# Expert FFN: carry the normalised token in the sorted row, move the first-layer weight copy to the Vector engine, and split the blank-row semaphore by pass

A Trainium2 kernel in raw Bass, reviewed for correctness before it was run.

## The reference

~~~python
import numpy as np
import jax
import jax.numpy as jnp
def _softmax(x, axis=-1):
    return jax.nn.softmax(x, axis=axis)
def _gelu(x):
    return jax.nn.gelu(x, approximate=True)
def _silu(x):
    return jax.nn.silu(x)
def _sigmoid(x):
    return jax.nn.sigmoid(x)
def _layernorm(x, axis=-1, eps=1e-05):
    m = jnp.mean(x, axis=axis, keepdims=True)
    v = jnp.var(x, axis=axis, keepdims=True)
    return (x - m) / jnp.sqrt(v + eps)
def _scatter_add(tgt, idx, src, axis=0):
    return tgt.at[idx].add(src)
def _segment_sum(src, seg, n):
    return jax.ops.segment_sum(src, seg, n)
kernel_name = 'mk_macaron_d1_jaxref_r8_68ff08'
def setup_inputs(seed: int=0):
    np.random.seed(seed)
    _w = jnp.asarray
    def _L0_attn_setup():
        import jax, jax.numpy as jnp
        import numpy as np
        D_MODEL = 128
        N_HEADS = 16
        D_K = D_MODEL // N_HEADS
        THETA = 10000.0
        def _rope(x, pos):
            half = D_K // 2
            inv_freq = THETA ** (-jnp.arange(0, half, dtype=jnp.float32) * 2.0 / D_K)
            ang = pos[:, None].astype(jnp.float32) * inv_freq[None, :]
            cos, sin = (jnp.cos(ang), jnp.sin(ang))
            x1, x2 = (x[..., 0::2], x[..., 1::2])
            r1 = x1 * cos - x2 * sin
            r2 = x1 * sin + x2 * cos
            out = jnp.stack([r1, r2], axis=-1).reshape(x.shape)
            return out
        key = jax.random.key(seed)
        ks = jax.random.split(key, 5)
        b, s = (4, 256)
        sc = 1.0 / np.sqrt(D_MODEL)
        return {'x': jax.random.normal(ks[0], (b, s, D_MODEL), dtype=jnp.float32), 'Wq': jax.random.normal(ks[1], (D_MODEL, D_MODEL), dtype=jnp.float32) * sc, 'Wk': jax.random.normal(ks[2], (D_MODEL, D_MODEL), dtype=jnp.float32) * sc, 'Wv': jax.random.normal(ks[3], (D_MODEL, D_MODEL), dtype=jnp.float32) * sc, 'Wo': jax.random.normal(ks[4], (D_MODEL, D_MODEL), dtype=jnp.float32) * sc}
    _L0_attn_in = _L0_attn_setup()
    def _L0_ffn_setup():
        import jax, jax.numpy as jnp
        import numpy as np
        B, S, D, F, E = (4, 256, 128, 512, 8)
        LN_EPS = 1e-05
        key = jax.random.key(seed)
        ks = jax.random.split(key, 6)
        sc = 0.02
        return {'x': jax.random.normal(ks[0], (B, S, D), dtype=jnp.float32), 'Wr': jax.random.normal(ks[1], (D, E), dtype=jnp.float32) * sc, 'br': jnp.zeros((E,), jnp.float32), 'ln_g': jnp.ones((D,), jnp.float32), 'ln_b': jnp.zeros((D,), jnp.float32), 'W1': jax.random.normal(ks[2], (E, D, F), dtype=jnp.float32) * sc, 'b1': jnp.zeros((E, F), jnp.float32), 'W2': jax.random.normal(ks[3], (E, F, D), dtype=jnp.float32) * sc, 'b2': jnp.zeros((E, D), jnp.float32)}
    _L0_ffn_in = _L0_ffn_setup()
    _d = {'L0_attn_x': _L0_attn_in['x'], 'L0_attn_Wq': _L0_attn_in['Wq'], 'L0_attn_Wk': _L0_attn_in['Wk'], 'L0_attn_Wv': _L0_attn_in['Wv'], 'L0_attn_Wo': _L0_attn_in['Wo'], 'L0_ffn_Wr': _L0_ffn_in['Wr'], 'L0_ffn_br': _L0_ffn_in['br'], 'L0_ffn_ln_g': _L0_ffn_in['ln_g'], 'L0_ffn_ln_b': _L0_ffn_in['ln_b'], 'L0_ffn_W1': _L0_ffn_in['W1'], 'L0_ffn_b1': _L0_ffn_in['b1'], 'L0_ffn_W2': _L0_ffn_in['W2'], 'L0_ffn_b2': _L0_ffn_in['b2']}
    _x0 = _d['L0_attn_x']
    _d['L0_attn_x'] = jax.random.normal(jax.random.fold_in(jax.random.key(seed), 1), (4, 1024, 128), dtype=_x0.dtype)
    del _x0
    return _d
def reference(L0_attn_x, L0_attn_Wq, L0_attn_Wk, L0_attn_Wv, L0_attn_Wo, L0_ffn_Wr, L0_ffn_br, L0_ffn_ln_g, L0_ffn_ln_b, L0_ffn_W1, L0_ffn_b1, L0_ffn_W2, L0_ffn_b2):
    def _L0_attn_ref(x, Wq, Wk, Wv, Wo):
        import jax, jax.numpy as jnp
        import numpy as np
        D_MODEL = 128
        N_HEADS = 16
        D_K = D_MODEL // N_HEADS
        THETA = 10000.0
        def _rope(x, pos):
            half = D_K // 2
            inv_freq = THETA ** (-jnp.arange(0, half, dtype=jnp.float32) * 2.0 / D_K)
            ang = pos[:, None].astype(jnp.float32) * inv_freq[None, :]
            cos, sin = (jnp.cos(ang), jnp.sin(ang))
            x1, x2 = (x[..., 0::2], x[..., 1::2])
            r1 = x1 * cos - x2 * sin
            r2 = x1 * sin + x2 * cos
            out = jnp.stack([r1, r2], axis=-1).reshape(x.shape)
            return out
        b, s, _ = x.shape
        pos = jnp.arange(s)
        def split_heads(t):
            return t.reshape(b, s, N_HEADS, D_K).transpose(0, 2, 1, 3).reshape(b * N_HEADS, s, D_K)
        q = split_heads(x @ Wq.T)
        k = split_heads(x @ Wk.T)
        v = split_heads(x @ Wv.T)
        q = _rope(q, pos)
        k = _rope(k, pos)
        score = jnp.einsum('bqd,bkd->bqk', q, k)
        causal = jnp.tril(jnp.ones((s, s), dtype=bool))
        score = jnp.where(causal[None], score, -jnp.inf)
        attn = jax.nn.softmax(score / jnp.sqrt(jnp.float32(D_K)), axis=-1)
        out = jnp.einsum('bqk,bkd->bqd', attn, v)
        out = out.reshape(b, N_HEADS, s, D_K).transpose(0, 2, 1, 3).reshape(b, s, D_MODEL)
        return out @ Wo.T
    def _L0_ffn_ref(x, Wr, br, ln_g, ln_b, W1, b1, W2, b2):
        import jax, jax.numpy as jnp
        import numpy as np
        B, S, D, F, E = (4, 256, 128, 512, 8)
        LN_EPS = 1e-05
        tokens_shape = x.shape[:-1]
        xt = x.reshape(-1, x.shape[-1])
        router_logits = xt @ Wr + br
        router_probs = jax.nn.softmax(router_logits, axis=-1)
        gates = jnp.max(router_probs, axis=-1, keepdims=True)
        idx = jnp.argmax(router_probs, axis=-1)
        onehot = jax.nn.one_hot(idx, E, dtype=xt.dtype)
        mu = jnp.mean(xt, axis=-1, keepdims=True)
        var = jnp.mean(jnp.square(xt - mu), axis=-1, keepdims=True)
        xn = (xt - mu) * jax.lax.rsqrt(var + LN_EPS) * ln_g + ln_b
        h = jnp.einsum('te,td,edf->tf', onehot, xn, W1) + b1[idx]
        h = jax.nn.relu(h)
        y = jnp.einsum('te,tf,efd->td', onehot, h, W2) + b2[idx]
        y = y * gates
        return y.reshape(tokens_shape + (y.shape[-1],))
    x = L0_attn_x
    x = x + 0.5 * _L0_ffn_ref(_layernorm(x, axis=-1), L0_ffn_Wr, L0_ffn_br, L0_ffn_ln_g, L0_ffn_ln_b, L0_ffn_W1, L0_ffn_b1, L0_ffn_W2, L0_ffn_b2)
    x = x + _L0_attn_ref(_layernorm(x, axis=-1), L0_attn_Wq, L0_attn_Wk, L0_attn_Wv, L0_attn_Wo)
    x = x + 0.5 * _L0_ffn_ref(_layernorm(x, axis=-1), L0_ffn_Wr, L0_ffn_br, L0_ffn_ln_g, L0_ffn_ln_b, L0_ffn_W1, L0_ffn_b1, L0_ffn_W2, L0_ffn_b2)
    return x
_drawn_inputs = setup_inputs
def setup_inputs(seed=0):
    import zlib
    import numpy as np
    out = dict(_drawn_inputs(seed))
    spreads = {'L0_ffn_br': (0.0, 0.381),
     'L0_ffn_ln_g': (1.0, 0.6),
     'L0_ffn_ln_b': (0.0, 0.8),
     'L0_ffn_b1': (0.0, 0.8),
     'L0_ffn_b2': (0.0, 0.452)}
    factors = {'L0_ffn_Wr': 2.753, 'L0_ffn_W1': 4.869, 'L0_ffn_W2': 3.81}
    for name, (base, spread) in spreads.items():
        noise = np.random.default_rng([zlib.crc32(name.encode()), seed]).standard_normal(out[name].shape)
        drawn = base * np.exp(spread * noise) if base else spread * noise
        out[name] = jnp.asarray(drawn.astype(out[name].dtype))
    for name, factor in factors.items():
        out[name] = (out[name] * factor).astype(out[name].dtype)
    return out
~~~

## The kernel before

This version passed the check below.

Parts that the change does not touch are left out, as marked.

~~~python
from contextlib import ExitStack, contextmanager
import numpy as np
import concourse.bass as bass
from concourse import mybir
F32 = mybir.dt.float32
BF16 = mybir.dt.bfloat16
U32 = mybir.dt.uint32
I32 = mybir.dt.int32
ALU = mybir.AluOpType
ACT = mybir.ActivationFunctionType
AX = mybir.AxisListType
B, S, D = 4, 1024, 128
H, DK = 16, 8
E, F = 8, 512
P = 128
NT = B * S // P
TB = S // P
FB = F // P
NS = NT + E
EPS = 1e-5
SCALE = DK ** -0.5
NEG = -1e30
QH = 4
NST = B * H // QH
RW = QH * DK
KINDS = 3
PR = KINDS * KINDS * DK
MR = KINDS
CH = 512
NCH = S // CH
CB = CH // P
TW = D + 4
MEAN, SCALING, HALF_GATE, NUMBER = range(D, TW)
W1W, W2W = F + FB, FB * D + D
CLEAR = 8
LR = 8
RING = 3
CONST = {}
_at = 0
for _name, _width in (("ident", P), ("before", P), ("mask", P), ("ramp", E), ("full", NT),
                      ("tri", E * E), ("tile", NS), ("number", NT), ("pad", 1), ("cos", S), ("sin", S)):
    CONST[_name] = (_at, _at + _width)
    _at += _width
CONST_W = _at
def constants():
# ... lines 46 to 48 left out
    i = np.arange(P)
    put("ident", np.eye(P))
    put("before", i[:, None] < i[None, :])
    put("mask", np.where(i[None, :] <= i[:, None], 0.0, NEG))
    put("ramp", np.arange(E, 0, -1))
    put("full", P * np.arange(NT))
    put("tri", (np.arange(E)[None, :] < np.arange(E)[:, None]).reshape(1, -1))
    put("tile", np.arange(NS))
    put("number", P * np.arange(NT)[None, :] + i[:, None])
    put("pad", B * S + i[:, None])
# ... lines 59 to 64 left out
    return t
def ds(start, size):
    return bass.ds(start, size)
@contextmanager
def steps(eng, start, end, step):
    with eng.Fori(start // step, end // step) as i:
        yield i * step
# ... lines 72 to 84 left out
def build(nc, x, Wp, Wr, br, ln, Wb1, W2, b2, const, out):
    ctx = ExitStack()
    with ctx:
        def sb(name, shape, dt=F32):
            return ctx.enter_context(nc.sbuf_tensor(name, shape, dt))
        n = Kept()
        n.x, n.Wp, n.Wr, n.br, n.ln, n.Wb1, n.W2, n.b2, n.const = x, Wp, Wr, br, ln, Wb1, W2, b2, const
        n.tok = sb("tok", [P, NT, TW])
        n.cst = sb("cst", [P, CONST_W])
        n.identb = sb("identb", [P, P], BF16)
        n.beforeb = sb("beforeb", [P, P], BF16)
        n.maskb = sb("maskb", [P, P], BF16)
        n.onesb = sb("onesb", [P, P], BF16)
        n.wproj = sb("wproj", [P, 6, D])
        n.wr = sb("wr", [P, E])
        n.gb = sb("gb", [P, 2])
        n.brb = sb("brb", [P, E])
        n.w1 = sb("w1", [P, E, W1W])
        n.w2 = sb("w2", [P, E, W2W])
        n.blank = sb("blank", [P, CLEAR, TW])
        n.stats = sb("stats", [P, NT, 6])
        n.var = sb("var", [P, NT])
        n.rstd = sb("rstd", [P, NT])
        n.shared = sb("shared", [P, NT, D])
        n.vals = sb("vals", [P, NST, TB, RW])
        n.ks = [sb(f"ks{i}", [PR + MR, QH * S], BF16) for i in range(RING)]
        n.vs = [sb(f"vs{i}", [P, TB, QH, 32]) for i in range(RING)]
        def c(name, rows=P):
            return n.cst[0:rows, CONST[name][0]:CONST[name][1]]
        n.q_dram = nc.dram_tensor("q_split", (KINDS * DK, NCH, B * H, CH), BF16, kind="Internal").ap()
        n.k_dram = nc.dram_tensor("k_split", (KINDS * DK, B * H, S), BF16, kind="Internal").ap()
        n.sort_dram = [nc.dram_tensor(f"sorted{r}", (NS * P, TW), F32, kind="Internal").ap() for r in range(2)]
        n.x_dram = nc.dram_tensor("x_after_first", (B * S, D), F32, kind="Internal").ap()
        def sem(name):
            return ctx.enter_context(nc.semaphore(name))
        n.x_loaded = [sem(f"x_loaded{b}") for b in range(B)]
        n.table_loaded, n.router_loaded, n.weights_loaded = sem("table_loaded"), sem("router_loaded"), sem("weights_loaded")
        n.blank_ready, n.blanks_written, n.numbered = sem("blank_ready"), sem("blanks_written"), sem("numbered")
        n.ring_init = sem("ring_init")
        n.c = c
        setup(nc, n)
        ffn(nc, n, 0, n.x_dram)
        project(nc, n)
        attention(nc, n)
        output_projection(nc, n)
        ffn(nc, n, 1, out.rearrange("b s d -> (b s) d"))
HEAD_W = CONST["cos"][0]
def setup(nc, n):
    with ExitStack() as ctx:
        block = ctx.enter_context(nc.Block())
        def load_x(eng, b):
            eng.dma_start(n.tok[:, b * TB:(b + 1) * TB, 0:D],
                          n.x[b].rearrange("(n p) d -> p n d", p=P)).then_inc(n.x_loaded[b], 16)
        @block.sync
        def _(sp):
            load_x(sp, 0)
            load_x(sp, 2)
            sp.dma_start(n.cst[:, 0:HEAD_W], n.const[:, 0:HEAD_W]).then_inc(n.table_loaded, 16)
            sp.dma_start(n.w1[:, :, :], n.Wb1).then_inc(n.weights_loaded, 16)
            sp.dma_start(n.cst[:, HEAD_W:], n.const[:, HEAD_W:]).then_inc(n.weights_loaded, 16)
            sp.dma_start(n.wproj[:, :, :], n.Wp).then_inc(n.weights_loaded, 16)
# ... lines 146 to 155 left out
        def _(dve):
            nc.vector.memset(n.onesb[:, :], 1.0)
            nc.vector.memset(n.blank[:, :, :], 0.0)
LOADS = 5
def first_block_pool(nc, pool, n):
    pool.wait_ge(n.table_loaded, 16)
    nc.gpsimd.tensor_copy(n.tok[:, :, NUMBER].bitcast(U32), n.c("number")).then_inc(n.numbered, 1)
    nc.gpsimd.tensor_copy(n.blank[:, :, NUMBER].bitcast(U32),
                          n.c("pad").to_broadcast([P, CLEAR])).then_inc(n.blank_ready, 1)
    link = Chain(pool, n.ring_init)
    link(nc.gpsimd.tensor_copy(n.maskb[:, :], n.c("mask")))
    for r in range(RING):
        link(nc.gpsimd.memset(n.ks[r][64:PR + MR, :], 1.0))
        link(nc.gpsimd.memset(n.vs[r][:, :, :, DK + 1:], 0.0))
        link(nc.gpsimd.memset(n.vs[r][:, :, :, DK:DK + 1], 1.0))
def write_blanks(sp, n):
    sp.wait_ge(n.blank_ready, 1)
    for r in range(2):
        for k in range(NS // CLEAR):
            sp.dma_start(n.sort_dram[r][k * CLEAR * P:(k + 1) * CLEAR * P, :].rearrange("(a p) d -> p a d", p=P),
                         n.blank[:, :, :]).then_inc(n.blanks_written, 16)
    sp.wait_ge(n.blanks_written, 16 * 2 * (NS // CLEAR))
    sp.wait_ge(n.weights_loaded, 16 * LOADS)
def token_stats(nc, dve, n, stat_done, link, ready):
    for t in range(NT):
        if ready is not None and t % TB == 0:
            dve.wait_ge(ready[t // TB], 16)
        nc.vector.bn_stats(n.stats[:, t, :], n.tok[:, t, 0:D]).then_inc(stat_done, 1)
    dve.wait_ge(stat_done, NT)
    mean, var = n.tok[:, :, MEAN], n.var[:, :]
    even, odd, sq_even, sq_odd = (n.stats[:, :, k] for k in (1, 4, 2, 5))
    link(nc.vector.tensor_tensor(mean, even, odd, ALU.add))
    link(nc.vector.tensor_scalar(mean, mean, 0.5, None, ALU.mult))
    link(nc.vector.tensor_tensor(var, sq_even, sq_odd, ALU.add))
    link(nc.vector.tensor_tensor(even, even, odd, ALU.subtract))
    link(nc.vector.scalar_tensor_tensor(even, even, 0.25, even, ALU.mult, ALU.mult))
    link(nc.vector.scalar_tensor_tensor(var, var, 1.0 / D, even, ALU.mult, ALU.add))
def rsqrt(nc, dve, link, out, var, shifted, root, corr, square_ready, root_ready, turn):
    nc.vector.tensor_scalar(shifted[:, :], var, EPS, None, ALU.add).then_inc(square_ready, 1)
    dve.wait_ge(root_ready, turn)
    link(nc.vector.reciprocal(out[:, :], root[:, :]))
    link(nc.vector.tensor_tensor(corr[:, :], out[:, :], out[:, :], ALU.mult))
    link(nc.vector.tensor_tensor(corr[:, :], corr[:, :], shifted[:, :], ALU.mult))
    link(nc.vector.tensor_scalar(corr[:, :], corr[:, :], -0.5, 1.5, ALU.mult, ALU.add))
    link(nc.vector.tensor_tensor(out[:, :], out[:, :], corr[:, :], ALU.mult))
def root_of(nc, act, root, shifted, square_ready, root_ready, turn):
    act.wait_ge(square_ready, turn)
    nc.scalar.activation(root[:, :], shifted[:, :], ACT.Sqrt).then_inc(root_ready, 1)
def ffn(nc, n, r, target):
    NCHK = NT // 4
    outer = ExitStack()
    with outer:
        def sb(name, shape, dt=F32):
            return outer.enter_context(nc.sbuf_tensor(f"f{r}_{name}", shape, dt))
        pos = sb("pos", [P, NT], U32)
        tile_expert = sb("tile_expert", [1, NS], I32)
        small = [sb(f"small{i}", [P, NT]) for i in range(6)]
        lg = [sb(f"lg{i}", [P, NT, E]) for i in range(3)]
# ... lines 214 to 220 left out
        with ExitStack() as ctx:
            def sem(name):
                return ctx.enter_context(nc.semaphore(f"f{r}_{name}"))
            psT = [ctx.enter_context(nc.psum_tensor(f"f{r}_psT{i}", [P, 512], F32)) for i in range(2)]
            psL = ctx.enter_context(nc.psum_tensor(f"f{r}_psL", [P, NT, E], F32))
            psR = ctx.enter_context(nc.psum_tensor(f"f{r}_psR", [P, NT, E], F32))
            psC = ctx.enter_context(nc.psum_tensor(f"f{r}_psC", [P, E], F32))
# ... lines 228 to 233 left out
            pos_ready, scattered, tables_rounded = sem("pos_ready"), sem("scattered"), sem("tables_rounded")
            block = ctx.enter_context(nc.Block())
            @block.vector
            def _(dve):
                link = Chain(dve, chain)
                token_stats(nc, dve, n, stat_done, link, n.x_loaded if r == 0 else None)
                rstd_u, scale, inv_u, shift, root, corr = small
                rsqrt(nc, dve, link, n.rstd, n.var[:, :], shift, root, corr, square_ready, root_ready, 1)
                link(nc.vector.tensor_tensor(scale[:, :], n.rstd[:, :], n.rstd[:, :], ALU.mult))
                link(nc.vector.tensor_tensor(scale[:, :], scale[:, :], n.var[:, :], ALU.mult))
                rsqrt(nc, dve, link, rstd_u, scale[:, :], shift, root, corr, square_ready, root_ready, 2)
                link(nc.vector.tensor_tensor(inv_u[:, :], shift[:, :], rstd_u[:, :], ALU.mult))
                link(nc.vector.tensor_tensor(n.tok[:, :, SCALING], n.rstd[:, :], rstd_u[:, :], ALU.mult))
                for t in range(NT):
                    nc.vector.tensor_scalar(n.shared[:, t, :], n.tok[:, t, 0:D], n.tok[:, t, MEAN:MEAN + 1],
                                            n.tok[:, t, SCALING:SCALING + 1],
                                            ALU.subtract, ALU.mult).then_inc(normed, 1)
                logit, other, rank = lg
                dve.wait_ge(logits_done, NT)
                dve.wait_ge(n.table_loaded, 16)
                dve.wait_ge(n.router_loaded, 16 * 3)
                link(nc.vector.tensor_tensor(logit[:, :, :], psL[:, :, :],
                                             inv_u[:, :].unsqueeze(2).to_broadcast([P, NT, E]), ALU.mult))
                link(nc.vector.tensor_tensor(logit[:, :, :], logit[:, :, :],
                                             n.brb[:, :].unsqueeze(1).to_broadcast([P, NT, E]), ALU.add))
                top, pick = small[4], small[5]
                link(nc.vector.reduce_max(top[:, :], logit[:, :, :], AX.X))
                topb = top[:, :].unsqueeze(2).to_broadcast([P, NT, E])
                link(nc.vector.tensor_tensor(other[:, :, :], logit[:, :, :], topb, ALU.is_equal))
                rampb = n.c("ramp").unsqueeze(1).to_broadcast([P, NT, E])
                link(nc.vector.tensor_tensor(other[:, :, :], other[:, :, :], rampb, ALU.mult))
                link(nc.vector.reduce_max(pick[:, :], other[:, :, :], AX.X))
                nc.vector.tensor_tensor(onehot[:, :, :], pick[:, :].unsqueeze(2).to_broadcast([P, NT, E]),
                                        rampb, ALU.is_equal).then_inc(onehot_ready, 1)
                nc.vector.tensor_tensor(logit[:, :, :], logit[:, :, :], topb, ALU.subtract).then_inc(shifted, 1)
                dve.wait_ge(exp_done, 1)
                link(nc.vector.reduce_sum(top[:, :], logit[:, :, :], AX.X))
                link(nc.vector.reciprocal(top[:, :], top[:, :]))
                link(nc.vector.tensor_scalar(n.tok[:, :, HALF_GATE], top[:, :], 0.5, None, ALU.mult))
                dve.wait_ge(ranks_done, 2)
                link(nc.vector.tensor_copy(cnt[:, :], psC[:, :]))
# ... lines 275 to 295 left out
            def _(pe):
# ... lines 297 to 303 left out
                for g in range(NCHK):
                    if g >= 2:
                        pe.wait_ge(turned_copied, g - 1)
                    for k in range(4):
                        pe.wait_ge(normed, 4 * g + k + 1)
                        nc.tensor.transpose(psT[g % 2][:, k * P:(k + 1) * P], n.shared[:, 4 * g + k, :],
                                            n.c("ident")).then_inc(turned, 1)
                    if g >= 1:
                        router(g - 1)
# ... lines 313 to 320 left out
                for k in range(NT):
                    last = nc.tensor.matmul(psC[:, :], n.onesb[:, :], onehot[:, k, :],
                                            start=(k == 0), stop=(k == NT - 1))
                last.then_inc(ranks_done, 1)
            @block.scalar
            def _(act):
                act.wait_ge(n.table_loaded, 16)
                nc.scalar.activation(n.identb[:, :], n.c("ident"), ACT.Copy)
                nc.scalar.activation(n.beforeb[:, :], n.c("before"), ACT.Copy).then_inc(tables_rounded, 1)
                for turn in (1, 2):
# ... lines 331 to 334 left out
                        act.wait_ge(logits_done, 4 * (g - 1))
                    nc.scalar.activation(xT[g % 2][:, :], psT[g % 2][:, :], ACT.Copy).then_inc(turned_copied, 1)
                act.wait_ge(shifted, 1)
                nc.scalar.activation(lg[0][:, :, :], lg[0][:, :, :], ACT.Exp).then_inc(exp_done, 1)
            @block.gpsimd
            def _(pool):
                if r == 0:
                    first_block_pool(nc, pool, n)
                    pool.wait_ge(n.numbered, 1)
                pool.wait_ge(n.blanks_written, 16 * 2 * (NS // CLEAR))
                pool.wait_ge(pos_ready, 1)
                for t in range(NT):
                    pool.indirect_dma_start(
                        out=n.sort_dram[r][:, :],
                        out_offset=bass.IndirectOffsetOnAxis(ap=pos[:, t:t + 1], axis=0),
                        in_=n.tok[:, t, :], in_offset=None).then_inc(scattered, 16)
                pool.wait_ge(scattered, 16 * NT)
            if r == 0:
                @block.sync
                def _(sp):
                    write_blanks(sp, n)
        with ExitStack() as ctx:
            def sem(name):
                return ctx.enter_context(nc.semaphore(f"g{r}_{name}"))
            def psum(name, width):
                return ctx.enter_context(nc.psum_tensor(f"g{r}_{name}", [P, width], F32))
            def ring(name, count, width):
                return [ctx.enter_context(nc.sbuf_tensor(f"g{r}_{name}{i}", [P, width], F32)) for i in range(count)]
            row = ring("row", LR, TW)
            xn, xnT = ring("xn", 2, D), ring("xnT", 2, P)
            hid, hidT = ring("hid", 2, F), ring("hidT", 2, F)
            yb, ys = ring("yb", 2, D), ring("ys", 4, D)
            w1s, w2s = ring("w1s", 4, W1W), ring("w2s", 4, W2W)
            psX, psH, psY = ([psum(f"{k}{i}", w) for i in range(2)] for k, w in (("psX", P), ("psH", F), ("psY", D)))
            loaded = [sem(f"loaded{i}") for i in range(LR)]
            y_stored = [sem(f"y_stored{i}") for i in range(LR)]
            x_normed, x_turned, x_ready, w1_ready, w2_ready, h_done, h_biased, h_ready, y_done, y_biased, y_ready = (
                sem(k) for k in ("x_normed", "x_turned", "x_ready", "w1_ready", "w2_ready", "h_done", "h_biased",
                                 "h_ready", "y_done", "y_biased", "y_ready"))
            block = ctx.enter_context(nc.Block())
            def run(eng, step):
                for t in range(-2, LR):
                    step(t, t % LR)
                with steps(eng, LR, NS - LR, LR) as t:
                    for k in range(LR):
                        step(t + k, k)
                for t in range(NS - LR, NS + 3):
                    step(t, t % LR)
            def there(t):
                return not isinstance(t, int) or 0 <= t < NS
            def expert_of(eng, t):
                return eng.value_load(tile_expert[0:1, ds(t, 1)], min_val=0, max_val=E - 1)
            @block.sync
            def _(sp):
                def load(t, k):
                    if there(t):
                        wait(sp, y_stored[k], (t - k) * (16 // LR))
                        sp.dma_start(row[k][:, :], n.sort_dram[r][ds(t * P, P), :]).then_inc(loaded[k], 16)
                run(sp, load)
            @block.tensor
            def _(pe):
                def turn_x(t, k):
                    if there(t):
                        pe.wait_ge(x_normed, t + 1)
                        wait(pe, x_ready, t - 1)
                        nc.tensor.transpose(psX[k % 2][:, :], xn[k % 2][:, :], n.c("ident")).then_inc(x_turned, 1)
                def hidden(t, k):
                    if there(t):
                        pe.wait_ge(x_ready, t + 1)
                        pe.wait_ge(w1_ready, t + 1)
                        wait(pe, h_biased, t - 1)
                        for f in range(FB):
                            last = nc.tensor.matmul(psH[k % 2][:, f * P:(f + 1) * P], w1s[k % 4][:, f * P:(f + 1) * P],
                                                    xnT[k % 2][:, :], start=True, stop=True)
                        last.then_inc(h_done, 1)
                def result(t, k):
                    if there(t):
                        pe.wait_ge(h_ready, t + 1)
                        pe.wait_ge(w2_ready, t + 1)
                        wait(pe, y_biased, t - 1)
                        for f in range(FB):
                            last = nc.tensor.matmul(psY[k % 2][:, :], hidT[k % 2][:, f * P:(f + 1) * P],
                                                    w2s[k % 4][:, f * D:(f + 1) * D], start=(f == 0), stop=(f == FB - 1))
                        last.then_inc(y_done, 1)
                def step(t, k):
                    hidden(t, k)
                    turn_x(t + 1, (k + 1) % LR)
                    result(t - 1, (k - 1) % LR)
                run(pe, step)
            @block.scalar
            def _(act):
                def x_copy(t, k):
                    if there(t):
                        act.wait_ge(x_turned, t + 1)
                        wait(act, h_done, t - 1)
                        nc.scalar.activation(xnT[k % 2][:, :], psX[k % 2][:, :], ACT.Identity,
                                             bias=n.gb[:, 1:2], scale=n.gb[:, 0:1]).then_inc(x_ready, 1)
                def relu(t, k):
                    if there(t):
                        act.wait_ge(h_biased, t + 1)
                        wait(act, y_done, t - 1)
                        nc.scalar.activation(hidT[k % 2][:, :], hid[k % 2][:, :], ACT.Relu).then_inc(h_ready, 1)
                def second_weights(t, k):
                    if there(t):
                        e = expert_of(act, t)
                        wait(act, y_biased, t - 3)
                        nc.scalar.activation(w2s[k % 4][:, :], n.w2[:, ds(e, 1), :], ACT.Copy).then_inc(w2_ready, 1)
                def step(t, k):
                    x_copy(t + 1, (k + 1) % LR)
                    relu(t, k)
                    second_weights(t + 1, (k + 1) % LR)
                run(act, step)
            @block.vector
            def _(dve):
                def normalise(t, k):
                    if there(t):
                        dve.wait_ge(loaded[k], (t - k) * (16 // LR) + 16)
                        wait(dve, x_turned, t - 1)
                        nc.vector.tensor_scalar(xn[k % 2][:, :], row[k][:, 0:D], row[k][:, MEAN:MEAN + 1],
                                                row[k][:, SCALING:SCALING + 1], ALU.subtract,
                                                ALU.mult).then_inc(x_normed, 1)
                def bias_hidden(t, k):
                    if there(t):
                        dve.wait_ge(h_done, t + 1)
                        wait(dve, h_ready, t - 1)
                        nc.vector.tensor_tensor(
                            hid[k % 2][:, :].rearrange("p (f t) -> p f t", f=FB),
                            psH[k % 2][:, :].rearrange("p (f t) -> p f t", f=FB),
                            w1s[k % 4][:, F:].unsqueeze(2).to_broadcast([P, FB, P]), ALU.add).then_inc(h_biased, 1)
                def weigh(t, k):
                    if there(t):
                        dve.wait_ge(y_done, t + 1)
                        nc.vector.tensor_tensor(yb[k % 2][:, :], psY[k % 2][:, :], w2s[k % 4][:, FB * D:],
                                                ALU.add).then_inc(y_biased, 1)
                def add_x(t, k):
                    if there(t):
                        if not (isinstance(t, int) and t < 4):
                            before = (k - 4) % LR
                            dve.wait_ge(y_stored[before], (t - 4 - before) * (16 // LR) + 16)
                        dve.wait_ge(y_biased, t + 1)
                        nc.vector.scalar_tensor_tensor(ys[k % 4][:, :], yb[k % 2][:, :], row[k][:, HALF_GATE:HALF_GATE + 1],
                                                       row[k][:, 0:D], ALU.mult, ALU.add).then_inc(y_ready, 1)
                def step(t, k):
                    bias_hidden(t, k)
                    weigh(t - 1, (k - 1) % LR)
                    normalise(t + 2, (k + 2) % LR)
                    add_x(t - 1, (k - 1) % LR)
                run(dve, step)
            @block.gpsimd
            def _(pool):
                def first_weights(t, k):
                    if there(t):
                        e = expert_of(pool, t)
                        wait(pool, h_biased, t - 3)
                        nc.gpsimd.tensor_copy(w1s[k % 4][:, :], n.w1[:, ds(e, 1), :]).then_inc(w1_ready, 1)
                def back(t, k):
                    if there(t):
                        pool.wait_ge(y_ready, t + 1)
                        pool.indirect_dma_start(
                            out=target, out_offset=bass.IndirectOffsetOnAxis(
                                ap=row[k][:, NUMBER:NUMBER + 1].bitcast(U32), axis=0),
                            in_=ys[k % 4][:, :], in_offset=None, bounds_check=B * S - 1,
                            oob_is_err=False).then_inc(y_stored[k], 16)
                def step(t, k):
                    first_weights(t + 2, (k + 2) % LR)
                    back(t - 2, (k - 2) % LR)
                run(pool, step)
                for k in range(LR):
                    pool.wait_ge(y_stored[k], 16 * (NS // LR))
def project(nc, n):
    NC8 = B * NCH
    QB = H // QH
    with ExitStack() as ctx:
        def sb(name, shape, dt=F32):
            return ctx.enter_context(nc.sbuf_tensor(f"p_{name}", shape, dt))
        def psum(name):
            return ctx.enter_context(nc.psum_tensor(f"p_{name}", [P, CH], F32))
        def sem(name):
            return ctx.enter_context(nc.semaphore(f"p_{name}"))
        small = [sb(f"small{i}", [P, NT]) for i in range(3)]
        an = [sb(f"an{i}", [P, CB, D]) for i in range(2)]
        anT = [sb(f"anT{i}", [P, CH]) for i in range(2)]
        rot = [[sb(f"rot{i}{k}", [P, CH]) for k in range(2)] for i in range(2)]
# ... lines 518 to 529 left out
        split_stored = [[sem(f"split_stored{i}{k}") for k in range(2)] for i in range(2)]
        block = ctx.enter_context(nc.Block())
        @block.vector
        def _(dve):
            link = Chain(dve, chain)
            token_stats(nc, dve, n, stat_done, link, x_back)
            rsqrt(nc, dve, link, n.rstd, n.var[:, :], *small, square_ready, root_ready, 1)
            def normalise(g, k):
                wait(dve, turned, g - 1)
                for j in range(CB):
                    last = nc.vector.tensor_scalar(an[k][:, j, :], n.tok[:, ds(g * CB + j, 1), 0:D],
                                                   n.tok[:, ds(g * CB + j, 1), MEAN], n.rstd[:, ds(g * CB + j, 1)],
                                                   ALU.subtract, ALU.mult)
                last.then_inc(normed, 1)
            def rotate(g, k):
                for i in range(2):
                    dve.wait_ge(proj_done[i], g + 1)
                    wait(dve, lo_done[i], g - 1)
                    nc.vector.tensor_tensor(rot[i][k][:, :], psP[i][0][:, :], n.c("cos")[:, k * CH:(k + 1) * CH],
                                            ALU.mult)
                    nc.vector.tensor_tensor(tmp[i][k][:, :], psP[i][1][:, :], n.c("sin")[:, k * CH:(k + 1) * CH],
                                            ALU.mult).then_inc(rotated[i], 1)
            def subtract_hi(g, k):
                for i in range(2):
                    dve.wait_ge(hi_done[i], g + 1)
                    nc.vector.tensor_tensor(rest[i][k][:, :], rot[i][k][:, :], part[i][k][0][:, :],
                                            ALU.subtract).then_inc(rest_done[i], 1)
            normalise(0, 0)
            normalise(1, 1)
            rotate(0, 0)
            normalise(2, 0)
            rotate(1, 1)
            subtract_hi(0, 0)
            normalise(3, 1)
            with steps(dve, 2, NC8 - 2, 2) as g:
                rotate(g, 0)
# ... lines 566 to 648 left out
        @block.gpsimd
        def _(pool):
            def add_pairs(g, k):
                for i in range(2):
                    pool.wait_ge(rotated[i], g + 1)
                    nc.gpsimd.tensor_tensor(rot[i][k][:, :], rot[i][k][:, :], tmp[i][k][:, :],
                                            ALU.add).then_inc(summed[i], 1)
            def subtract_mid(g, k):
                for i in range(2):
                    pool.wait_ge(mid_done[i], g + 1)
                    nc.gpsimd.tensor_tensor(part[i][k][2][:, :], rest[i][k][:, :], part[i][k][1][:, :],
                                            ALU.subtract).then_inc(lo_done[i], 1)
            add_pairs(0, 0)
            add_pairs(1, 1)
# ... lines 663 to 688 left out
def attention(nc, n):
# ... lines 690 to 694 left out
    UN = len(units)
    SC = UN * QH
# ... lines 697 to 700 left out
    HALF_TILES = len(tiles)
    tiles += [((h,), i) for i in range(CB, TB) for h in range(QH)]
    MT = len(tiles)
# ... lines 704 to 734 left out
    LAG = 2
    AHEAD = tile_total * tile_cost[0] // 2
    EXTRAS = [(1, "turn_max", 1, True), (3, "turn_out", 1, False), (7, "turn_out", 0, True),
# ... lines 738 to 740 left out
    USES = len(uses(False, False))
    def base(s, first):
        return len(before_loop) if first else len(before_loop) + len(uses(True, False)) + (s - 1) * USES
    PARITY = base(1, False) % 2
# ... lines 745 to 747 left out
    with ExitStack() as ctx:
        def sb(name, shape, dt=F32):
            return ctx.enter_context(nc.sbuf_tensor(f"a_{name}", shape, dt))
        def psum(name, width):
            return ctx.enter_context(nc.psum_tensor(f"a_{name}", [P, width], F32))
        def sem(name):
            return ctx.enter_context(nc.semaphore(f"a_{name}"))
        qs = [sb(f"qs{i}", [PR + MR, QH * S], BF16) for i in range(RING)]
        ks, vs = n.ks, n.vs
        MP = KINDS * QH * CB
# ... lines 758 to 770 left out
        QB = H // QH
# ... lines 772 to 777 left out
        STACK_DMAS = 1 + KINDS * NCH
        block = ctx.enter_context(nc.Block())
        def run(eng, stage):
            stage(0, 0, 0, True, False)
            with eng.Fori(0, (NST - 4) // RING) as i:
# ... lines 783 to 815 left out
        def _(pe):
# ... lines 817 to 833 left out
            def turn_max(s, half, index, ps):
                use(index)
                pe.wait_ge(split_done, 2 * s + half + 1)
                nc.tensor.transpose(ps[:, 0:P // 2].bitcast(BF16), maxparts[:, :], n.identb[:, :]).then_inc(use_done, 1)
            def turn_out(s, ch, index, ps):
                use(index)
# ... lines 840 to 897 left out
        def _(act):
            def exps(s, u):
                ch, j, q0, w = units[u]
                wait(act, pv_done, s * UN + u - 2)
                for h in range(QH):
                    act.wait_ge(scored, s * SC + u * QH + h + 1)
                    nc.scalar.activation(prob[:, u % RING, h, 0:w], psST[(u * QH + h) % 3][:, 0:w], ACT.Exp,
                                         scale=SCALE).then_inc(exp_done, 1)
            def copy_out(s, ch):
                act.wait_ge(pv_done, s * UN + half_end[ch])
# ... lines 908 to 919 left out
        def _(dve):
# ... lines 921 to 934 left out
            def copy_max(s, half, index, ps):
# ... lines 936 to 940 left out
                dve.sem_inc(maxT_ready, 1)
            def normalise(s, ch, index, ps):
                dve.wait_ge(use_done, index + 1)
                src = ps[:, 0:CH].rearrange("p (b h c) -> p b h c", b=CB, h=QH)
                nc.vector.reciprocal(recip[ch][:, :, :], src[:, :, :, DK]).then_inc(out_read, 1)
                dve.wait_ge(out_read, 2 * s + ch + 1)
                nc.vector.tensor_tensor(
                    n.shared[:, ds((s // QB) * TB + ch * CB, CB), ds((s % QB) * RW, RW)]
                    .rearrange("p j (h d) -> p j h d", h=QH),
                    src[:, :, :, 0:DK], recip[ch][:, :, :].unsqueeze(3).to_broadcast([P, CB, QH, DK]),
                    ALU.mult).then_inc(use_read, 1)
            def do(s, what, arg, index, ps):
                if what == "tile":
# ... lines 954 to 967 left out
        @block.gpsimd
        def _(pool):
            half_ready = {}
            for what, found in (("first", uses(True, False)), ("middle", uses(False, False))):
                for half, t in ((0, HALF_TILES - 1), (1, MT - 1)):
                    half_ready[what, half] = [k for k, (_, w, a) in enumerate(found) if (w, a) == ("tile", t)][0] + 1
            def split(s, half, count, order):
                pool.wait_ge(use_read, count)
                wait(pool, maxT_ready, 2 * s + half)
                src = rowmax[:, :, half * CB:(half + 1) * CB]
                done = order * 4
                def link(ins, k):
                    ins.then_inc(split_chain, 1)
                    pool.wait_ge(split_chain, done + k)
                zero = zeros[:, :, :]
                link(nc.gpsimd.tensor_tensor(maxpart[:, 0, :, :], zero, src, ALU.subtract), 1)
# ... lines 984 to 987 left out
                nc.gpsimd.tensor_tensor(maxpart[:, 2, :, :], zero, maxrest[1][:, :, :],
                                        ALU.subtract).then_inc(split_done, 1)
            def values(s, r):
                wait(pool, pv_done, (s - RING + 1) * UN + 1)
                nc.gpsimd.tensor_copy(vs[r][:, :, :, 0:DK],
                                      n.vals[:, ds(s, 1), :, :].rearrange("p s j (h d) -> p (s j) h d", h=QH)
                                      ).then_inc(v_ready, 1)
            def mask(s, u):
                pool.wait_ge(exp_done, s * SC + (u + 1) * QH)
                part = prob[:, u % RING, :, 0:P]
                nc.gpsimd.tensor_tensor(gate[:, u:u + 1], zeros[0:1, 0, 0:1], zeros[0:1, 0, 1:2], ALU.add)
                nc.gpsimd.affine_select(out=part, in_=part, compare_op=ALU.is_ge, fill=0.0, base=0,
                                        pattern=[[0, QH], [1, P]], channel_multiplier=-1).then_inc(masked, 1)
            def stage(s, r, turn, first, last):
# ... lines 1002 to 1008 left out
                if not last:
                    split(s + 1, 1, base(s, first) + half_ready["first" if first else "middle", 1], 2 * s + 3)
            pool.wait_ge(cleared, 1)
            nc.gpsimd.tensor_copy(vs[0][:, :, :, 0:DK],
                                  n.vals[:, 0, :, :].rearrange("p j (h d) -> p j h d", h=QH)).then_inc(v_ready, 1)
# ... lines 1014 to 1016 left out
def output_projection(nc, n):
    QB = H // QH
    G = NT // CB
    with ExitStack() as ctx:
        oT = [ctx.enter_context(nc.sbuf_tensor(f"o_T{i}", [P, CH], F32)) for i in range(2)]
        psT = [ctx.enter_context(nc.psum_tensor(f"o_psT{i}", [P, CH], F32)) for i in range(2)]
        psY = [ctx.enter_context(nc.psum_tensor(f"o_psY{i}", [P, CH], F32)) for i in range(2)]
        turned, turned_copied, projected, added = (ctx.enter_context(nc.semaphore(f"o_{k}")) for k in (
# ... lines 1025 to 1051 left out
        def _(dve):
            for g in range(G):
                dve.wait_ge(projected, g + 1)
                part = n.tok[:, g * CB:(g + 1) * CB, 0:D]
                nc.vector.tensor_tensor(part, part, psY[g % 2][:, :].rearrange("p (j d) -> p j d", j=CB),
                                        ALU.add).then_inc(added, 1)
_OUT = (B, S, D)
def kernel(**inputs):
# ... lines 1060 to 1077 left out
    args = {k: nc.dram_tensor(f"in_{k}", a.shape, mybir.dt.from_np(a.dtype), kind="ExternalInput").ap()
            for k, a in arrays.items()}
    out = nc.dram_tensor("out_x", _OUT, F32, kind="ExternalOutput").ap()
# ... lines 1081 to 1084 left out
~~~

## The change

The row scattered to `sort_dram` now holds x, its normalised form, the half gate and the token number. The expert loop can therefore transpose the normalised half directly and needs no second normalise step. `n.shared` becomes a view of `n.tok[:, :, D:2 * D]`, and the means move to their own tile `n.mean`. The Vector engine takes over the copy of an expert's first weights, so the Pool queue only returns results, one step earlier than before. Blank rows get one semaphore per pass, so the first pass does not wait for the second pass's blanks.

~~~diff
--- before.py
+++ after.py
@@ -28,12 +28,12 @@
 MR = KINDS
 CH = 512
 NCH = S // CH
 CB = CH // P
-TW = D + 4
-MEAN, SCALING, HALF_GATE, NUMBER = range(D, TW)
+TW = 2 * D + 2
+HALF_GATE, NUMBER = 2 * D, 2 * D + 1
 W1W, W2W = F + FB, FB * D + D
-CLEAR = 8
+CLEAR = 4
 LR = 8
 RING = 3
 CONST = {}
 _at = 0
@@ -100,13 +100,14 @@
         n.gb = sb("gb", [P, 2])
         n.brb = sb("brb", [P, E])
         n.w1 = sb("w1", [P, E, W1W])
         n.w2 = sb("w2", [P, E, W2W])
+        n.mean = sb("mean", [P, NT])
         n.blank = sb("blank", [P, CLEAR, TW])
         n.stats = sb("stats", [P, NT, 6])
         n.var = sb("var", [P, NT])
         n.rstd = sb("rstd", [P, NT])
-        n.shared = sb("shared", [P, NT, D])
+        n.shared = n.tok[:, :, D:2 * D]
         n.vals = sb("vals", [P, NST, TB, RW])
         n.ks = [sb(f"ks{i}", [PR + MR, QH * S], BF16) for i in range(RING)]
         n.vs = [sb(f"vs{i}", [P, TB, QH, 32]) for i in range(RING)]
         def c(name, rows=P):
@@ -118,9 +119,10 @@
         def sem(name):
             return ctx.enter_context(nc.semaphore(name))
         n.x_loaded = [sem(f"x_loaded{b}") for b in range(B)]
         n.table_loaded, n.router_loaded, n.weights_loaded = sem("table_loaded"), sem("router_loaded"), sem("weights_loaded")
-        n.blank_ready, n.blanks_written, n.numbered = sem("blank_ready"), sem("blanks_written"), sem("numbered")
+        n.blank_ready, n.numbered = sem("blank_ready"), sem("numbered")
+        n.blanks_written = [sem(f"blanks_written{r}") for r in range(2)]
         n.ring_init = sem("ring_init")
         n.c = c
         setup(nc, n)
         ffn(nc, n, 0, n.x_dram)
@@ -172,18 +174,17 @@
     sp.wait_ge(n.blank_ready, 1)
     for r in range(2):
         for k in range(NS // CLEAR):
             sp.dma_start(n.sort_dram[r][k * CLEAR * P:(k + 1) * CLEAR * P, :].rearrange("(a p) d -> p a d", p=P),
-                         n.blank[:, :, :]).then_inc(n.blanks_written, 16)
-    sp.wait_ge(n.blanks_written, 16 * 2 * (NS // CLEAR))
+                         n.blank[:, :, :]).then_inc(n.blanks_written[r], 16)
     sp.wait_ge(n.weights_loaded, 16 * LOADS)
 def token_stats(nc, dve, n, stat_done, link, ready):
     for t in range(NT):
         if ready is not None and t % TB == 0:
             dve.wait_ge(ready[t // TB], 16)
         nc.vector.bn_stats(n.stats[:, t, :], n.tok[:, t, 0:D]).then_inc(stat_done, 1)
     dve.wait_ge(stat_done, NT)
-    mean, var = n.tok[:, :, MEAN], n.var[:, :]
+    mean, var = n.mean[:, :], n.var[:, :]
     even, odd, sq_even, sq_odd = (n.stats[:, :, k] for k in (1, 4, 2, 5))
     link(nc.vector.tensor_tensor(mean, even, odd, ALU.add))
     link(nc.vector.tensor_scalar(mean, mean, 0.5, None, ALU.mult))
     link(nc.vector.tensor_tensor(var, sq_even, sq_odd, ALU.add))
@@ -242,12 +243,12 @@
                 link(nc.vector.tensor_tensor(scale[:, :], n.rstd[:, :], n.rstd[:, :], ALU.mult))
                 link(nc.vector.tensor_tensor(scale[:, :], scale[:, :], n.var[:, :], ALU.mult))
                 rsqrt(nc, dve, link, rstd_u, scale[:, :], shift, root, corr, square_ready, root_ready, 2)
                 link(nc.vector.tensor_tensor(inv_u[:, :], shift[:, :], rstd_u[:, :], ALU.mult))
-                link(nc.vector.tensor_tensor(n.tok[:, :, SCALING], n.rstd[:, :], rstd_u[:, :], ALU.mult))
+                link(nc.vector.tensor_tensor(scale[:, :], n.rstd[:, :], rstd_u[:, :], ALU.mult))
                 for t in range(NT):
-                    nc.vector.tensor_scalar(n.shared[:, t, :], n.tok[:, t, 0:D], n.tok[:, t, MEAN:MEAN + 1],
-                                            n.tok[:, t, SCALING:SCALING + 1],
+                    nc.vector.tensor_scalar(n.shared[:, t, :], n.tok[:, t, 0:D], n.mean[:, t:t + 1],
+                                            scale[:, t:t + 1],
                                             ALU.subtract, ALU.mult).then_inc(normed, 1)
                 logit, other, rank = lg
                 dve.wait_ge(logits_done, NT)
                 dve.wait_ge(n.table_loaded, 16)
@@ -340,9 +341,9 @@
             def _(pool):
                 if r == 0:
                     first_block_pool(nc, pool, n)
                     pool.wait_ge(n.numbered, 1)
-                pool.wait_ge(n.blanks_written, 16 * 2 * (NS // CLEAR))
+                pool.wait_ge(n.blanks_written[r], 16 * (NS // CLEAR))
                 pool.wait_ge(pos_ready, 1)
                 for t in range(NT):
                     pool.indirect_dma_start(
                         out=n.sort_dram[r][:, :],
@@ -360,17 +361,19 @@
                 return ctx.enter_context(nc.psum_tensor(f"g{r}_{name}", [P, width], F32))
             def ring(name, count, width):
                 return [ctx.enter_context(nc.sbuf_tensor(f"g{r}_{name}{i}", [P, width], F32)) for i in range(count)]
             row = ring("row", LR, TW)
-            xn, xnT = ring("xn", 2, D), ring("xnT", 2, P)
+            xnT = ring("xnT", 2, P)
             hid, hidT = ring("hid", 2, F), ring("hidT", 2, F)
             yb, ys = ring("yb", 2, D), ring("ys", 4, D)
             w1s, w2s = ring("w1s", 4, W1W), ring("w2s", 4, W2W)
             psX, psH, psY = ([psum(f"{k}{i}", w) for i in range(2)] for k, w in (("psX", P), ("psH", F), ("psY", D)))
+            gate = ctx.enter_context(nc.sbuf_tensor(f"g{r}_gate", [1, 2], F32))
+            gate_ready = sem("gate_ready")
             loaded = [sem(f"loaded{i}") for i in range(LR)]
             y_stored = [sem(f"y_stored{i}") for i in range(LR)]
-            x_normed, x_turned, x_ready, w1_ready, w2_ready, h_done, h_biased, h_ready, y_done, y_biased, y_ready = (
-                sem(k) for k in ("x_normed", "x_turned", "x_ready", "w1_ready", "w2_ready", "h_done", "h_biased",
+            x_turned, x_ready, w1_ready, w2_ready, h_done, h_biased, h_ready, y_done, y_biased, y_ready = (
+                sem(k) for k in ("x_turned", "x_ready", "w1_ready", "w2_ready", "h_done", "h_biased",
                                  "h_ready", "y_done", "y_biased", "y_ready"))
             block = ctx.enter_context(nc.Block())
             def run(eng, step):
                 for t in range(-2, LR):
@@ -394,11 +397,11 @@
             @block.tensor
             def _(pe):
                 def turn_x(t, k):
                     if there(t):
-                        pe.wait_ge(x_normed, t + 1)
+                        pe.wait_ge(loaded[k], (t - k) * (16 // LR) + 16)
                         wait(pe, x_ready, t - 1)
-                        nc.tensor.transpose(psX[k % 2][:, :], xn[k % 2][:, :], n.c("ident")).then_inc(x_turned, 1)
+                        nc.tensor.transpose(psX[k % 2][:, :], row[k][:, D:2 * D], n.c("ident")).then_inc(x_turned, 1)
                 def hidden(t, k):
                     if there(t):
                         pe.wait_ge(x_ready, t + 1)
                         pe.wait_ge(w1_ready, t + 1)
@@ -445,15 +448,13 @@
                     second_weights(t + 1, (k + 1) % LR)
                 run(act, step)
             @block.vector
             def _(dve):
-                def normalise(t, k):
-                    if there(t):
-                        dve.wait_ge(loaded[k], (t - k) * (16 // LR) + 16)
-                        wait(dve, x_turned, t - 1)
-                        nc.vector.tensor_scalar(xn[k % 2][:, :], row[k][:, 0:D], row[k][:, MEAN:MEAN + 1],
-                                                row[k][:, SCALING:SCALING + 1], ALU.subtract,
-                                                ALU.mult).then_inc(x_normed, 1)
+                def first_weights(t, k):
+                    if there(t):
+                        e = expert_of(dve, t)
+                        wait(dve, h_done, t - 3)
+                        nc.vector.tensor_copy(w1s[k % 4][:, :], n.w1[:, ds(e, 1), :]).then_inc(w1_ready, 1)
                 def bias_hidden(t, k):
                     if there(t):
                         dve.wait_ge(h_done, t + 1)
                         wait(dve, h_ready, t - 1)
@@ -476,30 +477,25 @@
                                                        row[k][:, 0:D], ALU.mult, ALU.add).then_inc(y_ready, 1)
                 def step(t, k):
                     bias_hidden(t, k)
                     weigh(t - 1, (k - 1) % LR)
-                    normalise(t + 2, (k + 2) % LR)
+                    first_weights(t + 2, (k + 2) % LR)
                     add_x(t - 1, (k - 1) % LR)
                 run(dve, step)
             @block.gpsimd
             def _(pool):
-                def first_weights(t, k):
-                    if there(t):
-                        e = expert_of(pool, t)
-                        wait(pool, h_biased, t - 3)
-                        nc.gpsimd.tensor_copy(w1s[k % 4][:, :], n.w1[:, ds(e, 1), :]).then_inc(w1_ready, 1)
                 def back(t, k):
                     if there(t):
                         pool.wait_ge(y_ready, t + 1)
+                        nc.gpsimd.tensor_tensor(gate[:, 0:1], gate[:, 1:2], gate[:, 1:2], ALU.add)
                         pool.indirect_dma_start(
                             out=target, out_offset=bass.IndirectOffsetOnAxis(
                                 ap=row[k][:, NUMBER:NUMBER + 1].bitcast(U32), axis=0),
                             in_=ys[k % 4][:, :], in_offset=None, bounds_check=B * S - 1,
                             oob_is_err=False).then_inc(y_stored[k], 16)
-                def step(t, k):
-                    first_weights(t + 2, (k + 2) % LR)
-                    back(t - 2, (k - 2) % LR)
-                run(pool, step)
+                nc.gpsimd.memset(gate[:, :], 0.0).then_inc(gate_ready, 1)
+                pool.wait_ge(gate_ready, 1)
+                run(pool, lambda t, k: back(t - 1, (k - 1) % LR))
                 for k in range(LR):
                     pool.wait_ge(y_stored[k], 16 * (NS // LR))
 def project(nc, n):
     NC8 = B * NCH
@@ -537,9 +533,9 @@
             def normalise(g, k):
                 wait(dve, turned, g - 1)
                 for j in range(CB):
                     last = nc.vector.tensor_scalar(an[k][:, j, :], n.tok[:, ds(g * CB + j, 1), 0:D],
-                                                   n.tok[:, ds(g * CB + j, 1), MEAN], n.rstd[:, ds(g * CB + j, 1)],
+                                                   n.mean[:, ds(g * CB + j, 1)], n.rstd[:, ds(g * CB + j, 1)],
                                                    ALU.subtract, ALU.mult)
                 last.then_inc(normed, 1)
             def rotate(g, k):
                 for i in range(2):
~~~

## The check

The check is the build for the chip, then a run in the instruction-level simulator with its race detector on. The run must end, and the outputs must be finite and agree with the reference within bounds. The ways it can end:

A. it passes
B. a data race: two accesses to the same memory (SBUF, PSUM or DRAM) that nothing orders, a PSUM bank conflict among them
C. a semaphore race: a wait that different increments can meet, or an increment or clear that is not ordered with a wait and can change what the wait sees
D. deadlock or hang: instructions wait on each other for ever, whether the build finds the cycle, the simulator stops, or the run times out
E. NaN or inf turns up in an output or on the way
F. wrong values: finite, but they differ from the reference by more than the check allows
G. a read of memory that was never written or still holds another tile's data, or an access out of bounds
H. the build refuses the kernel: no space, an operand or instruction that the hardware rules do not allow, or a check of the builder such as low-precision accumulation
I. the chip stops the program with an error

## The review, before the run

**Aliasing of `n.shared` into `n.tok`.** The x columns are 0:128, the normalised or attention columns 128:256, the half gate 256 and the number 257. The reload in `project`, the residual add in `output_projection` and the Pool write of `NUMBER` touch disjoint columns. The previous version already let Pool write strided `NUMBER` while DVE read `n.tok[:, t, 0:D]`, so interleaved columns are not a conflict. Dynamic slices are now taken of a view, as `n.sort_dram[r][ds(t * P, P), :]` already does.

**Scatter of the whole row.** Pool waits on `pos_ready`. DVE reaches that only after `dve.wait_ge(logits_done, NT)`, and PE produced those logits after waiting on every `normed`. Columns 128:256 are therefore complete. `HALF_GATE` is linked before, and `NUMBER` is covered by `numbered`. No column is unwritten.

**`scale` reused.** Its last reader is the `shifted` write inside `rsqrt`, ordered by `square_ready` and `root_ready`. The new product is linked before the 32 normalise instructions read it. The arithmetic is unchanged.

**Blanks.** NS/CLEAR = 40/4 = 10 DMAs per pass, so 160 on each `blanks_written[r]`, and the wait is 160. The second pass's blanks may still be in flight when the first block ends. `n.blank` is never written again, and pass 1 waits on its own semaphore before scattering.

**`row[k]`.** PE waits `loaded[k]` ≥ (t−k)·2+16, which is the (t−k)/8+1-th load. DVE `add_x` and the Pool offsets do not wait on `loaded` directly. They are ordered through x_turned, x_ready, h_done, h_biased, h_ready, y_done, y_biased and y_ready. A reload waits for `y_stored[k]` of t−8, which follows the transpose of that row.

**`w1s[k % 4]`.** `first_weights(t)` waits `h_done` ≥ t−3, so PE has finished t−4. The DVE bias read of t−4 is finished because `bias_hidden(t-2)`, earlier in the queue, waited `h_ready` ≥ t−3. The bias read of tile t follows its own copy through PE's `w1_ready` wait and `h_done`.

**Deadlock.** In DVE step t, `bias_hidden` already waited `h_done` ≥ t+1, so `first_weights(t+2)`, needing t−1, adds no blocking. Its two prologue copies come before the first `h_done` wait. PE `hidden(t+1)` needs the copy made in DVE step t−1. Pool now runs `back(t-1)`. The prologue covers tiles up to 6, the loop 7 to 30 and the epilogue 31 to 39, so each `y_stored` reaches 80 as awaited.

**Space.** `tok` grows to 33,024 bytes per partition while `shared` (16,384) goes. The row ring grows from 4,224 to 8,256 and `xn` (1,024) goes. The expert phase gains about 3 KB. The visible persistent tiles take about 143 KB and this phase about 39 KB. Even with several KB for the tiles not shown, that stays under the roughly 208 KiB which the Trainium skill's SBUF page gives as usable. PSUM tiles are unchanged.

**Build rules.** `value_load` and register-held slices were already used on ACT and Pool, and DVE already took dynamic slices. The copy has the same shapes as the old Pool copy.

**Least trusted place.** In `back`, `nc.gpsimd.tensor_tensor(gate[:, 0:1], gate[:, 1:2], gate[:, 1:2], ALU.add)` writes the same element for every tile, and no semaphore lies between two of these writes. The attention mask used a separate column per unit, `gate[:, u:u+1]`. Input and output columns differ, and the memset is awaited through `gate_ready`, so there is no read after write. What remains is write after write on one partition, hence on one Q7 core. The GPSIMD page warns about reads of partitions that a different core wrote, and this is not that case. In-order writes by one engine should be accepted, but the visible code does not prove how strict the detector is.

Chances: A 0.64, B 0.19, C 0.02, D 0.03, E 0.01, F 0.03, G 0.02, H 0.05, I 0.01.

Forecast: A

## The result

The version failed with a data race.

~~~text
RaceCondition: Single-core race (core 0)
WRITE(g0_gate) without proper synchronization with prior op WRITE(g0_gate) which is Pool instruction #51, but this WRITE is only synchronized with Pool instructions through #49.
Prior Instruction I-2465 :  PL TensorTensor wait:S[g0_y_ready]>=1 out=[dt.float32@g0_gate_set:[[2, 1], [1, 1]]] in=[dt.float32@g0_gate_set+1:[[2, 1], [1, 1]], dt.float32@g0_gate_set+1:[[2, 1], [1, 1]]] op=AluOpType.add 
Current Instruction I-2470 :  PL TensorTensor wait:S[g0_y_ready]>=2 out=[dt.float32@g0_gate_set:[[2, 1], [1, 1]]] in=[dt.float32@g0_gate_set+1:[[2, 1], [1, 1]], dt.float32@g0_gate_set+1:[[2, 1], [1, 1]]] op=AluOpType.add 
~~~

## The repair

A later version passed the same check. Against the failing version:

~~~diff
--- before.py
+++ after.py
@@ -362,19 +362,19 @@
             def ring(name, count, width):
                 return [ctx.enter_context(nc.sbuf_tensor(f"g{r}_{name}{i}", [P, width], F32)) for i in range(count)]
             row = ring("row", LR, TW)
             xnT = ring("xnT", 2, P)
             hid, hidT = ring("hid", 2, F), ring("hidT", 2, F)
             yb, ys = ring("yb", 2, D), ring("ys", 4, D)
             w1s, w2s = ring("w1s", 4, W1W), ring("w2s", 4, W2W)
             psX, psH, psY = ([psum(f"{k}{i}", w) for i in range(2)] for k, w in (("psX", P), ("psH", F), ("psY", D)))
             gate = ctx.enter_context(nc.sbuf_tensor(f"g{r}_gate", [1, 2], F32))
-            gate_ready = sem("gate_ready")
+            gate_ready, gated = sem("gate_ready"), sem("gated")
             loaded = [sem(f"loaded{i}") for i in range(LR)]
             y_stored = [sem(f"y_stored{i}") for i in range(LR)]
             x_turned, x_ready, w1_ready, w2_ready, h_done, h_biased, h_ready, y_done, y_biased, y_ready = (
                 sem(k) for k in ("x_turned", "x_ready", "w1_ready", "w2_ready", "h_done", "h_biased",
                                  "h_ready", "y_done", "y_biased", "y_ready"))
             block = ctx.enter_context(nc.Block())
             def run(eng, step):
                 for t in range(-2, LR):
                     step(t, t % LR)
@@ -479,20 +479,21 @@
                     bias_hidden(t, k)
                     weigh(t - 1, (k - 1) % LR)
                     first_weights(t + 2, (k + 2) % LR)
                     add_x(t - 1, (k - 1) % LR)
                 run(dve, step)
             @block.gpsimd
             def _(pool):
                 def back(t, k):
                     if there(t):
+                        wait(pool, gated, t)
                         pool.wait_ge(y_ready, t + 1)
-                        nc.gpsimd.tensor_tensor(gate[:, 0:1], gate[:, 1:2], gate[:, 1:2], ALU.add)
+                        nc.gpsimd.tensor_tensor(gate[:, 0:1], gate[:, 1:2], gate[:, 1:2], ALU.add).then_inc(gated, 1)
                         pool.indirect_dma_start(
                             out=target, out_offset=bass.IndirectOffsetOnAxis(
                                 ap=row[k][:, NUMBER:NUMBER + 1].bitcast(U32), axis=0),
                             in_=ys[k % 4][:, :], in_offset=None, bounds_check=B * S - 1,
                             oob_is_err=False).then_inc(y_stored[k], 16)
                 nc.gpsimd.memset(gate[:, :], 0.0).then_inc(gate_ready, 1)
                 pool.wait_ge(gate_ready, 1)
                 run(pool, lambda t, k: back(t - 1, (k - 1) % LR))
                 for k in range(LR):
~~~

## Which parts matter

Each of these was run through the same check:

- only the part of the repair at lines 371 to 371 (from `gate_ready = sem("gate_ready")`) of the failing version: failed with a data race, as before

## Why

**The fault.** For each tile, `back` runs `nc.gpsimd.tensor_tensor(gate[:, 0:1], gate[:, 1:2], gate[:, 1:2], ALU.add)`. Every one of these adds writes the same element, `gate[0, 0]`. In the failing version this instruction increments no semaphore, so no later instruction can wait directly on its completion.

**How the message arises.** Before `run`, Pool awaits its own memset: `nc.gpsimd.memset(gate[:, :], 0.0).then_inc(gate_ready, 1)` followed by `pool.wait_ge(gate_ready, 1)`.

- `back(0)` then waits for `y_ready` to reach 1 and writes column 0. The message shows this as I-2465, `wait:S[g0_y_ready]>=1`, Pool instruction #51.
- `back(1)` waits for `y_ready` to reach 2 and writes the same bytes. This is I-2470, `wait:S[g0_y_ready]>=2`.

The only wait on I-2470 is on DVE's counter, so the question is whether that count implies anything about Pool's earlier add. The second increment of `y_ready` comes from `add_x(1)`. That call waits on `y_biased` and, because of `if not (isinstance(t, int) and t < 4)`, waits on no `y_stored`. Nothing Pool did in `back(0)` is therefore behind the count. The checker knows only Pool instructions through #49 to be finished, and #51 lies beyond that.

This is not confined to the start. From t = 4 on, `add_x(t)` waits for the store of tile t−4, so `y_ready` ≥ t+1 can say something about `back(t-4)` at most. It never covers `back(t-1)`, which wrote the same element last. The detector stopped at the first pair, so the later pairs are read from the code.

**The repair.** Two lines do the ordering and need each other. `.then_inc(gated, 1)` counts completed adds, one per tile. `wait(pool, gated, t)` holds tile t's add until t of them, those of tiles 0 to t−1, are complete. The order is real: the wait follows the completion of the instruction whose write is overwritten, so the race is removed and not hidden from the check.

The third changed line only declares the semaphore. Run alone, it failed with a data race, as before. The increment alone and the wait alone were not run. By the code, the increment alone orders nothing, and the wait alone would never be met once t reaches 1.

The repair changes nothing else. The view of `n.shared`, the wider row, the split `blanks_written`, the weight copy on the Vector engine and the `row[k]` ordering all stand in a version that passed. None of them caused a failure of this check.

**Not settled.** The message does not map #49 and #50 to source lines. #49 is consistent with the awaited memset, since that is the last Pool instruction Pool itself awaits before `back(0)`. The purpose of the add is not stated either. The message shows only that the `y_ready` wait is attached to it. Giving each tile its own column would also remove the shared element, but that was not run.

## On a chip

Probably only the checker objects: every add writes 0.0 + 0.0, and no instruction shown reads column 0 of `gate`, so the order of the two writes cannot change a result. The Trainium skill's GPSIMD page also gives partition 0 to one Q7 core, which starts its share of the next instruction only after finishing the last. This rests on the code and that page; no chip run is shown.

## The review in hindsight

The review found the exact instruction and named it the least trusted place, with "no semaphore lies between two of these writes". It then forecast A on this step: "In-order writes by one engine should be accepted". That was assumed. The argument from a single Q7 core concerns what the hardware would do, while the check here wanted a semaphore to order the two writes.

The printed code gave reason to doubt the step. `split` in the attention block follows Pool instructions with `ins.then_inc(split_chain, 1)` and `pool.wait_ge(split_chain, done + k)`. `first_block_pool` passes even memsets of disjoint memory through `link`. The new code itself awaits its own memset through `gate_ready` before the next Pool instruction. A kernel that relied on Pool's program order would not need Pool to wait on its own instructions in this way (the definition of `Chain`, behind `link`, is left out of the print).

The review also did not ask what `y_ready` ≥ 2 implies about Pool. `add_x(1)` waits on no `y_stored`, so the count implies nothing about the first add. That would have left the write after write with nothing but Pool's program order, and so with B if the check does not count that order.

The traces of blanks, `row[k]`, `w1s`, deadlock and space agree with the passing repaired version.

## What to carry to other kernels

With this race detector in the check, the two Pool writes of the same bytes needed a semaphore order that starts at the first write's completion. It is not a rule seen for every engine: the matmuls that accumulate into `psY` have no wait between them and stand in versions that passed. Program order did not count here, although the value was constant and nothing read it. For any small scratch or dummy output added inside a loop, ask which semaphore proves that the previous trip's write finished. If the only wait is on another engine's counter, follow that counter back and see which of this engine's own instructions it really covers.
